# A change to a kernel

A Trainium2 kernel in raw Bass. Each change is traced through the code before it is run; then its result is given, and at the end why.

## The inputs

The reference program's inputs, by name, type and shape:

~~~text
L0_attn_x: float32 [4, 1024, 128]
L0_attn_w_q: float32 [128, 128]
L0_attn_w_k: float32 [128, 128]
L0_attn_w_v: float32 [128, 128]
L0_ffn_wg: float32 [128, 8]
L0_ffn_W: float32 [8, 128, 128]
L0_ffn_b: float32 [8, 128]
L1_attn_Wu: float32 [128, 128]
L1_attn_bu: float32 [128]
L1_attn_Wv: float32 [128, 128]
L1_attn_bv: float32 [128]
L1_attn_W1: float32 [64, 64]
L1_attn_b1: float32 [64]
L1_attn_W2: float32 [64, 64]
L1_attn_b2: float32 [64]
L1_attn_W3: float32 [64, 128]
L1_attn_b3: float32 [128]
L1_attn_Wo: float32 [128, 128]
L1_attn_bo: float32 [128]
L1_ffn_Wg: float32 [128, 8]
L1_ffn_W1: float32 [8, 128, 256]
L1_ffn_b1: float32 [8, 256]
L1_ffn_W2: float32 [8, 256, 128]
L1_ffn_b2: float32 [8, 128]
~~~

## The kernel

This version passes the check below. Parts that the changes do not touch are left out, as marked.

~~~python
from contextlib import ExitStack
import numpy as np
import concourse.bass as bass
from concourse import mybir
F32 = mybir.dt.float32
BF16 = mybir.dt.bfloat16
I32 = mybir.dt.int32
ALU = mybir.AluOpType
ACT = mybir.ActivationFunctionType
X = mybir.AxisListType.X
P = 128
D = 128
B, L = 4, 1024
T = B * L
NT = T // P
J = L // P
# ... lines 17 to 22 left out
UNROLL = 8
# ... lines 24 to 27 left out
KS = (0, 4, 2, 10, 1, 9, 5, 13)
NC = len(KS)
# ... lines 30 to 33 left out
HALF = 2
W = (B // HALF) * D
# ... lines 36 to 47 left out
def dft_matrices():
    t = np.arange(P)
    fw = np.zeros((NC, 4, P, P))
    iv = np.zeros((NC, 4, P, P))
# ... lines 52 to 92 left out
def constants():
    c = np.zeros((P, NCONST), np.float32)
    p = np.arange(P)
    put = lambda name, v: c.__setitem__((slice(None), slice(*CONST[name])), np.broadcast_to(v, (P, CONST[name][1] - CONST[name][0])))
    put("ident", np.eye(P))
    put("before", (p[:, None] < p[None, :]))
    put("mask", np.where(p[None, :] > p[:, None], -1e38, 0.0))
    e = np.arange(E)
    put("rank", np.repeat(E - e, NT))
    put("e_cap", np.repeat(e * CAP, NT))
    put("carry", np.tile(np.arange(NT) > 0, E))
    t = np.arange(L, dtype=np.float32).reshape(J, P).T
    put("decay", 0.5 * np.exp(np.float32(-0.01) * t))
    put("minus_half", -0.5)
    put("tile_no", np.repeat(np.arange(TILES1), E))
    token = np.arange(T).reshape(NT, P).T
    c = c.view(np.int32)
    for name, v in (("token", token), ("token2", 2 * token), ("token2b", 2 * token + 1)):
        c[:, slice(*CONST[name])] = v
    return c.view(np.float32)
R0_REL, R0_OH, R0_CUM = 2, 6, 11
R1_REL, R1_M2, R1_OH, R1_CUM = 17, 22, 27, 33
RAD_F = 22
N_FILL = (TILES0 + TILES1 + NT) // 8
N_L1W = 2 + E + 4
# ... lines 118 to 124 stand in the diff
ADD_AT = 21
W1_RING = 4
RING = (16, 12)
POOL_SUMS = (2, 5)
LAYER_TURNS = 16 * TILES0 // RING[0]
def turn(l, n):
    return 16 * (n // RING[l] + 1) + l * LAYER_TURNS
def projections_at(n):
    at = {1: [(0, 1)]}
    for b in range(1, B):
        at[J * b - 4] = [(b, 0)]
# ... lines 136 to 152 stand in the diff
            return ([("yt", 4 * h + k)] if k < 4 else []) + ([("wo", 4 * h + k - 1)] if k else [])
    return []
def two_layer_kernel(nc, x_in, cst_in, rope_in, fw_in, iv_in, pe_in, wqk_in, wvg_in, w0_in, b0_in,
                     fsmall_in, wv_in, wu_in, wg1_in, bvuo_in, wo_in,
                      w1_in, b1_in, w2_in, b2_in, out):
    ctx = ExitStack()
    with ctx:
        def sb(name, shape, dt=F32):
            return ctx.enter_context(nc.sbuf_tensor(name, shape, dt))
        def ps(name, shape):
            return ctx.enter_context(nc.psum_tensor(name, shape, F32))
        def sem(name):
            return ctx.enter_context(nc.semaphore(name))
        slots0 = nc.dram_tensor("slots0", (SLOTS0, ROWW), F32, kind="Internal").ap()
        slots1 = nc.dram_tensor("slots1", (SLOTS1, ROWW), F32, kind="Internal").ap()
        moe0 = nc.dram_tensor("moe0", (T, D), F32, kind="Internal").ap()
        moe1 = nc.dram_tensor("moe1", (2 * T, D), F32, kind="Internal").ap()
        xres = sb("xres", [P, NT, D])
        row = sb("row", [P, NT, ROWW])
        xT = sb("xT", [P, T])
        cst = sb("cst", [P, NCONST])
        identb = sb("identb", [P, P], BF16)
        beforeb = sb("beforeb", [P, P], BF16)
        maskb = sb("maskb", [P, P], BF16)
        onesb = sb("onesb", [P, P], BF16)
# ... lines 178 to 188 left out
        mats = sb("mats", [P, NC, 4, P])
        hspec = sb("hspec", [P, NC, 2, D])
# ... lines 191 to 197 left out
        ys = sb("ys", [P, UNROLL, D])
        xsT = sb("xsT", [P, 2, P])
        hT = sb("hT", [P, 2, 2, P])
# ... lines 201 to 203 left out
        xsT0 = [hT[:, :, :, :].rearrange("p n f q -> p (n f q)"), late[:, 0:GROUP * P]]
# ... lines 205 to 242 left out
        negmax = part(NT)
        rsum = part(NT)
        rrec = part(NT)
        y0 = part(J * D, "p (j d) -> p j d", d=D)
        qk = [part(2 * L, "p (a m) -> p a m", a=2) for _ in range(2)]
        rtmp = part(2 * 512, "p (a m) -> p a m", a=2)
        prob = [part(L) for _ in range(2)]
        pT = [part(L, "p (j q) -> p j q", q=P) for _ in range(2)]
        hx, ht = (w1[:, :, :].rearrange("p e h -> p (e h)")[:, n * L:(n + 1) * L] for n in range(2))
        hg, pe_sb = (w2[:, :, :].rearrange("p e h -> p (e h)")[:, n * L:(n + 1) * L] for n in range(2))
        fw_small = w1r[:, :, :].rearrange("p n h -> p (n h)")[:, 0:2 * FO + D + 2]
        filt_v, filt_spec = ys, hspec
        filt_pm = hx.rearrange("p (a j w) -> p a j w", a=2, w=D)
        filt_ej = ht[:, 0:4 * D].rearrange("p (s x w) -> p s x w", s=2, w=D)
        filt_uv = hg[:, 0:4 * D].rearrange("p (s a w) -> p s a w", s=2, w=D)
        f1w, f2w = fw_small[0:FO, 0:FO], fw_small[0:FO, FO:2 * FO]
        f3w = fw_small[0:FO + 1, 2 * FO:2 * FO + D]
        f1b, f2b = fw_small[0:FO, 2 * FO + D:2 * FO + D + 1], fw_small[0:FO, 2 * FO + D + 1:2 * FO + D + 2]
        place[0] = 0
        uu = part(NT * D, "p (i d) -> p i d", d=D)
        vv = [part(J * W, "p (j w) -> p j w", w=W) for _ in range(HALF)]
        spec0 = part(NC * 2 * W)
        spec = [a.rearrange("p (c a w) -> p c a w", a=2, w=W) for a in (spec0, xT[:, :])]
        yT = spec0
        moe_back = [a[:, n * 1024:(n + 1) * 1024].rearrange("p (i k d) -> p i k d", k=2, d=D)
# ... lines 268 to 274 stand in the diff
        w0_rows = w0[:, :, :].rearrange("p e d -> p (e d)")[:, 0:4 * ROWW].rearrange("p (n w) -> p n w", w=ROWW)
        row_slots = [[xs[:, m, :] for m in range(UNROLL)] + [a[:, m, :] for m in range(RING[l] - UNROLL)]
                     for l, a in enumerate((w1r_rows, w0_rows))]
        S = [ps(f"psS{n}", [P, 2, 512]) for n in range(2)]
        TP = [ps(f"psT{n}", [P, 512]) for n in range(2)]
        O = [ps(f"psO{n}", [P, 512]) for n in range(2)]
        SB = [S[0][:, 0, :], S[0][:, 1, :], S[1][:, 0, :], S[1][:, 1, :]]
        TO = [TP[0][:, :], TP[1][:, :], O[0][:, :], O[1][:, :]]
        def col(name, shape=None, **kw):
            a = cst[:, CONST[name][0]:CONST[name][1]]
            return a.rearrange(shape, **kw) if shape else a
        def ei(a):
            return a[:, :, :].rearrange("p e i -> p i e")
        def flat(a):
            return a[:, :, :].rearrange("p e i -> p (e i)")
        def over_e(a):
            return a[:, :].unsqueeze(1).to_broadcast([P, E, NT])
        ident = col("ident")
        x_loaded = [sem(f"x_loaded{g}") for g in range(B)]
        cst_loaded = sem("cst_loaded")
        w_a_loaded = sem("w_a_loaded")
        filt_loaded = sem("filt_loaded")
        fw_loaded = sem("fw_loaded")
        rope_loaded = sem("rope_loaded")
        moe0_w_loaded = sem("moe0_w_loaded")
        l1_w_loaded = sem("l1_w_loaded")
        b2_loaded = sem("b2_loaded")
        iv_loaded = [sem(f"iv_loaded{c}") for c in range(NC)]
# ... lines 303 to 329 left out
        hspec_done = sem("hspec_done")
        rt = sem("rt")
# ... lines 332 to 355 left out
        e_h = sem("e_h")
# ... lines 357 to 362 left out
        uv_taken = sem("uv_taken")
# ... lines 364 to 369 left out
        rad = sem("rad")
        x_full = sem("x_full")
        pmul = sem("pmul")
        x_free = sem("x_free")
        y_ready = sem("y_ready")
        b_full = sem("b_full")
        b_free = sem("b_free")
        conv_done = sem("conv_done")
        yt_full = sem("yt_full")
        yt_free = sem("yt_free")
        wo_full = sem("wo_full")
        wo_done = sem("wo_done")
        back_loaded = [sem(f"back_loaded{n}") for n in range(NT // 4)]
        gated2 = sem("gated2")
        out_a = sem("out_a")
        out_ready = sem("out_ready")
        pool_gated = sem("pool_gated")
        pool_added = sem("pool_added")
        out_ready_pool = sem("out_ready_pool")
        stored = sem("stored")
        T_USES, O_USES = [], []
        for n in range(NT):
            T_USES += [("p", n, c) for c in range((n % J + 4) // 4)]
            if n == FILT_RADIX_AT - 1:
                T_USES += [("h", 0), ("h", 1)]
            if n in (FILT_DFT_AT, FILT_DFT_AT + 1):
                T_USES += [("f", 2 * (n - FILT_DFT_AT) + u) for u in range(2)]
            if n:
                O_USES.append(("o", n - 1))
# ... lines 399 to 405 stand in the diff
        O_USES += [("o", NT - 1), ("g", B - 1)]
        T_AT = {use: u for u, use in enumerate(T_USES)}
        O_AT = {use: u for u, use in enumerate(O_USES)}
        SECOND = [n for n in range(NT) if n % J >= 4]
        def t_bank(*use):
            return TP[T_AT[use] % 2]
        def o_bank(*use):
            return O[O_AT[use] % 2]
        def pt_full_at(n, c):
            return sum(use[0] == "p" for use in T_USES[:T_AT[("p", n, c)] + 1])
        def wait_emptied(eng, uses, u):
            if u < 2:
                return
            kind, n, *c = uses[u - 2]
            if kind == "p":
                eng.wait_ge(*((pt_dve, SECOND.index(n) + 1) if c[0] else (pt_act, n + 1)))
            else:
                if kind == "t":
                    n += 2 * B
# ... lines 425 to 431 stand in the diff
            C_USES.append(("wo", 4 * h + 3))
        C_AT = {use: u for u, use in enumerate(C_USES)}
        def c_bank(*use):
            return SB[2 + C_AT[use] % 2]
        def wait_c_emptied(eng, *use):
            if C_AT[use] >= 2:
                kind, n = C_USES[C_AT[use] - 2]
                eng.wait_ge({"inv": b_free, "yt": yt_free, "wo": wo_done}[kind], n + 1)
        S_USES = [("pr", 0), ("pr", 1), ("s", 0)]
        for n in range(NT):
            for b, h in projections_at(n):
                S_USES += [("pr", 4 * b + 2 * h + u) for u in range(2)]
            if n + 1 < NT:
                S_USES.append(("s", n + 1))
        LAST_S, seen = {}, {}
        for use in S_USES:
            slot = use[1] % 2 if use[0] == "s" else (use[1] + 1) % 2
            LAST_S[use] = seen.get(slot)
            seen[slot] = use
        def wait_sent_back(eng, l, n):
            eng.wait_ge(sent_back[n % RING[l]], turn(l, n))
        def wait_hidden(eng, n):
            eng.wait_ge(e_hd if n % 2 else e_ha, n // 2 + 1)
        def radix_forward(eng, steps, count, v, a, pm_, ej_, uv_):
# ... lines 456 to 520 left out
        def _(sp):
            xv = x_in.rearrange("b (j p) d -> b p j d", p=P)
            for g in range(B):
                sp.dma_start(xres[:, J * g:J * (g + 1), :], xv[g]).then_inc(x_loaded[g], 16)
                if g == 0:
                    sp.dma_start(cst[:, :], cst_in).then_inc(cst_loaded, 16)
                    sp.dma_start(wvg, wvg_in).then_inc(w_a_loaded, 16)
            sp.dma_start(mats[:, :, :, :], fw_in).then_inc(fw_loaded, 16)
            sp.dma_start(wqk, wqk_in).then_inc(rope_loaded, 16)
            sp.dma_start(rope, rope_in).then_inc(rope_loaded, 16)
            sp.dma_start(w0[:, :, :], w0_in).then_inc(moe0_w_loaded, 16)
            sp.dma_start(y0.rearrange("p j d -> p (j d)"), b0_in.rearrange("e d -> (e d)").partition_broadcast(P)).then_inc(moe0_w_loaded, 16)
            sp.dma_start(b2[:, :, :].rearrange("p e d -> p (e d)"), b2_in.rearrange("e d -> (e d)").partition_broadcast(P)).then_inc(b2_loaded, 16)
            sp.dma_start(bias[:, :], bvuo_in.partition_broadcast(P)).then_inc(b2_loaded, 16)
            sp.wait_ge(fill_ready, 2)
            for dst, n in ((slots0, TILES0), (slots1, TILES1)):
                for i in range(0, n, 8):
                    sp.dma_start(dst[i * P:(i + 8) * P, :].rearrange("(i p) w -> p i w", p=P),
                                 xs[:, :, :]).then_inc(prefilled, 16)
            for i in range(0, NT, 8):
                sp.dma_start(moe0[i * P:(i + 8) * P, :].rearrange("(i p) w -> p i w", p=P),
                             xs[:, :, 0:D]).then_inc(prefilled, 16)
            def expert_rows(l, src, n_tiles):
                for m, slot in enumerate(row_slots[l]):
                    sp.dma_start(slot, src[m * P:(m + 1) * P, :]).then_inc(xs_loaded[m], 16)
                with sp.Fori(1, n_tiles // RING[l]) as it:
                    for m, slot in enumerate(row_slots[l]):
                        sp.wait_ge(sent_back[m], it * 16 + l * LAYER_TURNS)
                        n = it * RING[l] + m
                        sp.dma_start(slot, src[bass.ds(n * P, P), :]).then_inc(xs_loaded[m], 16)
            sp.wait_ge(rad_f, RAD_F)
            for a, b in ((w1[:, :, 0:H1], w1_in.rearrange("e d h -> d e h")), (w1[:, :, H1:H1 + 2], b1_in),
                         (w2[:, :, :].rearrange("p e (f o) -> p e f o", f=2), w2_in.rearrange("e (f p) o -> p e f o", p=P)),
                         (wv[:, :], wv_in), (wu[:, :], wu_in), (wg1[:, :], wg1_in), (wo[:, :], wo_in)):
                for e in (range(E) if b.ndim == 4 else [None]):
                    sp.dma_start(a if e is None else a[:, e], b if e is None else b[:, e]).then_inc(l1_w_loaded, 16)
            sp.wait_ge(prefilled, 16 * N_FILL)
            sp.wait_ge(sent0, 16 * NT)
            expert_rows(0, slots0, TILES0)
            for m in range(RING[0]):
                sp.wait_ge(sent_back[m], LAYER_TURNS)
            for g in range(B):
                if g:
# ... lines 564 to 570 stand in the diff
            expert_rows(1, slots1, TILES1)
            for m in range(RING[1]):
                sp.wait_ge(sent_back[m], LAYER_TURNS + 16 * (TILES1 // RING[1]))
            sp.wait_ge(wo_done, NT // 4)
            for q in range(NT // 4):
                sp.dma_start(moe_back[q], moe1[q * 1024:(q + 1) * 1024, :].rearrange(
                    "(i p k) d -> p i k d", p=P, k=2)).then_inc(back_loaded[q], 16)
            ov = out.rearrange("b (j p) d -> p (b j) d", p=P)
            for q in range(NT // 4):
                if q in POOL_SUMS:
                    sp.wait_ge(out_ready_pool, POOL_SUMS.index(q) + 1)
                else:
                    sp.wait_ge(out_ready, q - sum(r < q for r in POOL_SUMS) + 1)
                sp.dma_start(ov[:, 4 * q:4 * q + 4, :], xres[:, 4 * q:4 * q + 4, :]).then_inc(stored, 16)
            sp.wait_ge(stored, 16 * (NT // 4))
        @block.gpsimd
        def _(pool):
            pool.memset(xs[:, :, 0:D], 0.0).then_inc(fill_ready, 1)
            pool.memset(xs[:, :, D:ROWW].bitcast(I32), 1 << 24).then_inc(fill_ready, 1)
            pool.memset(onesb[:, :], 1.0).then_inc(ones_done, 1)
            pool.memset(ones8[:, :], 1.0).then_inc(ones_done, 1)
            pool.wait_ge(cst_loaded, 16)
            ids = row[:, :, D:ROWW].rearrange("p i w -> p (i w)").bitcast(I32)
            pool.tensor_copy(ids, col("token").bitcast(I32)).then_inc(ids_done, 1)
            def inverse_std(k, a=0, n=J):
                g = slice(J * (k % B) + a, J * (k % B) + a + n)
# ... lines 597 to 605 left out
            def send_back(l, n, dst, bound):
# ... lines 607 to 609 left out
                pool.indirect_dma_start(
                    dst[:, :], bass.IndirectOffsetOnAxis(ap=row_slots[l][m][:, D:ROWW].bitcast(I32), axis=0),
                    ys[:, n % UNROLL, :], None, bounds_check=bound, oob_is_err=False).then_inc(sent_back[m], 16)
# ... lines 613 to 641 left out
            for g in range(B):
                tiles = slice(J * g, J * g + J)
                if g < B - 1:
# ... lines 645 to 651 left out
                else:
                    inverse_std(B + g, 0, J // 2)
                    inverse_std(B + g, J // 2, J // 2)
                    break
                inverse_std(B + g)
                pool.wait_ge(rstd_done, J * (B + g + 1))
# ... lines 658 to 686 left out
        def _(act):
# ... lines 688 to 690 left out
            for o, name in ((identb, "ident"), (beforeb, "before"), (maskb, "mask")):
                act.activation(o[:, :], col(name), ACT.Copy).then_inc(casts_done, 1)
            def take_transposes(k0):
                for u in range(2):
                    act.wait_ge(tr_full, k0 + u + 1)
                    act.activation(xT[:, 512 * ((k0 + u) % 8):512 * ((k0 + u) % 8) + 512], TP[u][:, :],
                                   ACT.Copy).then_inc(tr_free, 1)
            def take_values(g):
                take_transposes(2 * g)
                for u in range(4):
# ... lines 701 to 704 left out
                    act.activation(vsb[:, i:i + 2, :], pv[:, :, 0:D], ACT.Copy)
                    act.activation(lg[:, :, i:i + 2].rearrange("p e i -> p i e"), pv[:, :, D:VGW],
                                   ACT.Copy).then_inc(vg_free, 1)
# ... lines 708 to 719 left out
            for g in range(B):
                take_values(g)
            filter_layer(1)
            act.wait_ge(rt, R0_REL)
            act.activation(flat(expl), flat(rel), ACT.Exp).then_inc(rt_exp, 1)
            filter_tanh(1)
            def filter_values():
                act.wait_ge(f_full, 3)
                for j in range(J):
                    act.activation(filt_v[:, j, :], t_bank("h", j // 4)[:, (j % 4) * D:(j % 4) * D + D], ACT.Copy,
                                   scale=col("decay")[:, j:j + 1]).then_inc(filt_v_done, 1)
            def filter_spectrum(u):
                act.wait_ge(fs_full, u + 1)
                act.activation(hspec[:, 2 * u:2 * u + 2, :, :].rearrange("p c a d -> p (c a d)"),
                               t_bank("f", u)[:, :], ACT.Copy).then_inc(fs_free, 1)
            def filter_class0():
                act.wait_ge(fs_free, 4)
                for a in range(2):
                    act.activation(hspec0[:, a, :, :], hspec[:, 0, a, :].unsqueeze(1).to_broadcast([P, 2, D]),
                                   ACT.Copy).then_inc(hspec_done, 1)
                act.wait_ge(hspec_done, 2)
                act.activation(hspec0[0:1, 1, :, :], hspec0[0:1, 1, :, :], ACT.Copy, scale=0.0).then_inc(hspec_done, 1)
                act.activation(hspec0[0:1, 0, 1, :], hspec[0:1, 0, 1, :], ACT.Copy).then_inc(hspec_done, 1)
            def split_bias(k):
# ... lines 744 to 746 left out
                act.activation(biasb[PARTS[k], :], bias[PARTS[k], :], ACT.Copy).then_inc(split_done, 1)
# ... lines 748 to 756 left out
            def take_pt(n):
# ... lines 758 to 761 left out
                act.activation(pT[n % 2][:, 0:k, :].rearrange("p j q -> p (j q)"), t_bank("p", n, 0)[:, 0:k * P],
                               ACT.Copy).then_inc(pt_act, 1)
            def norm_rows(g, third):
                act.wait_ge(nbias_done, g + 1)
                for i in range(J * g + 3 * third, J * g + min(3 * third + 3, J)):
                    act.activation(row[:, i, 0:D], xres[:, i, :], ACT.Identity, bias=nbias[:, i:i + 1],
                                   scale=rstd[:, i:i + 1]).then_inc(xn_done, 1)
            def take_gates(g):
                for u in (2 * g, 2 * g + 1):
                    act.wait_ge(tr_full, 2 * B + u + 1)
                    act.activation(xT[:, 512 * u:512 * u + 512], t_bank("t", u)[:, :], ACT.Copy).then_inc(tr_free, 1)
                act.wait_ge(g_full, g + 1)
                act.activation(lg[:, :, J * g:J * g + J].rearrange("p e i -> p i e"),
                               o_bank("g", g)[:, 0:J * E].rearrange("p (i e) -> p i e", e=E), ACT.Copy).then_inc(lg1_done, 1)
            exp_rows(0)
            for n in range(NT):
                take_pt(n)
                if n + 1 < NT:
                    exp_rows(n + 1)
                if n == FILT_RADIX_AT - 1:
                    filter_values()
                if n in (FILT_DFT_AT, FILT_DFT_AT + 1):
                    for u in range(2):
                        filter_spectrum(2 * (n - FILT_DFT_AT) + u)
                if n == FILT_DFT_AT + 2:
                    filter_class0()
                if 0 <= n - SPLIT_AT < 2 * len(PARTS) and (n - SPLIT_AT) % 2 == 0:
                    split_bias((n - SPLIT_AT) // 2)
# ... lines 790 to 796 stand in the diff
                        act.wait_ge(e_y[0], e - 1)
                    act.activation(xsT0[e % 2], t_bank("x", e)[:, :], ACT.Copy).then_inc(e_xT[0], 1)
            def take_projection(u):
                act.wait_ge(uvg_full, u + 1)
                q = u % 8
                b, j = divmod(4 * q, J)
                o = vv[b // 2][:, j:j + 4, (b % 2) * D:(b % 2 + 1) * D] if u < 8 else uu[:, 4 * q:4 * q + 4, :]
                act.activation(o, SB[u % 4].rearrange("p (t d) -> p t d", d=D), ACT.Copy).then_inc(uv_taken, 1)
            take_projection(0)
            take_projection(1)
            take_gates(B - 1)
            take_projection(2)
            act.wait_ge(rt, R1_REL)
            act.activation(flat(expl), flat(rel), ACT.Exp).then_inc(rt_exp, 1)
            take_projection(3)
            act.wait_ge(rt, R1_M2)
            act.activation(em2[:, :], m2[:, :], ACT.Exp).then_inc(rt_exp, 1)
            for u in range(4, 16):
                take_projection(u)
# ... lines 816 to 826 stand in the diff
                if n >= W1_RING:
                    act.wait_ge(e_h, n - W1_RING + 1)
                    wait_hidden(act, n - W1_RING)
                act.activation(w1r[:, n % W1_RING, :], w1[:, bass.ds(e, 1), :].rearrange("p e h -> p (e h)"),
                               ACT.Copy).then_inc(e_w1, 1)
            def take_rows(n):
                act.wait_ge(e_t[1], n + 1)
                if n >= 2:
                    act.wait_ge(e_h, n - 1)
                act.activation(xsT[:, n % 2, :], TP[n % 2][:, 0:P], ACT.Copy).then_inc(e_xT[1], 1)
            def hidden(n):
                act.wait_ge(e_h, n + 1)
                if n >= 2:
                    act.wait_ge(e_y[1], n - 1)
                for f in range(2):
                    last = act.activation(hT[:, n % 2, f, :], S[0][:, n % 2, f * P:(f + 1) * P], ACT.Relu,
                                          bias=w1r[:, n % W1_RING, H1 + f:H1 + f + 1])
                last.then_inc(e_ha, 1)
            act.wait_ge(expert_ready, 1)
            for n in range(-3, TILES1):
                if n + 3 < TILES1:
                    copy_w1(n + 3)
                if 0 <= n + 2 < TILES1:
                    take_rows(n + 2)
                if 0 <= n + 1 < TILES1 and n % 2:
                    hidden(n + 1)
                for kind, k in conv_pe_at(n):
                    if kind == "inv":
                        take_inverse(k)
                    if kind == "yt":
                        take_y(k)
            for q in range(NT // 4):
                act.wait_ge(back_loaded[q], 16)
                for t in range(4):
                    i = 4 * q + t
                    last = act.activation(moe_back[q][:, t, 1, :], moe_back[q][:, t, 1, :], ACT.Copy,
                                          scale=gate2[:, i:i + 1])
                last.then_inc(gated2, 1)
        @block.tensor
        def _(pe):
            def mm(o, lhsT, rhs, start=True, stop=True):
                return pe.matmul(o, lhsT, rhs, start=start, stop=stop)
            def transpose_tokens(k):
                for u in range(2):
                    n = 2 * k + u
                    if n >= 2:
                        pe.wait_ge(tr_free, n - 1)
                    for q in range(4):
                        i = 4 * (n % 8) + q
                        pe.wait_ge(xn_done, NT * (k // B) + i + 1)
# ... lines 877 to 888 left out
            def routing_counts(k):
                pe.wait_ge(rt, (R0_OH, R1_OH)[k])
                if k:
                    pe.wait_ge(lg1_done, B)
# ... lines 893 to 910 left out
            def dft(o, a, c, s):
                for n in range(2):
                    mm(o[n], mats[:, c, 2 * n, :], a[:, 0, :], stop=False)
                    last = mm(o[n], mats[:, c, 2 * n + 1, :], a[:, 1, :], start=False)
                last.then_inc(s, 1) if s else None
            def filter_spectrum(u):
                pe.wait_ge(fw_loaded, 16)
                pe.wait_ge(rad_f, RAD_F)
                wait_emptied(pe, T_USES, T_AT[("f", u)])
                for c in (2 * u, 2 * u + 1):
                    o = t_bank("f", u)[:, 256 * (c % 2):256 * (c % 2) + 256].rearrange("p (a w) -> p a w", a=2)
                    dft([o[:, 0, :], o[:, 1, :]], filt_spec[:, c, :, :], c, fs_full if c % 2 else None)
# ... lines 923 to 957 left out
            def weigh_values(n):
# ... lines 959 to 961 left out
                for j in range(i + 1):
                    if j == 4:
                        pe.wait_ge(pt_dve, SECOND.index(n) + 1)
                    last = mm(o_bank("o", n)[:, 0:D], pT[n % 2][:, j, :], vsb[:, b * J + j, :], start=j == 0, stop=j == i)
                last.then_inc(o_full, 1)
            def gates(g):
                for u in (2 * g, 2 * g + 1):
                    wait_emptied(pe, T_USES, T_AT[("t", u)])
                    for q in range(4):
                        pe.wait_ge(xn_done, NT + 4 * u + q + 1)
                        last = pe.transpose(t_bank("t", u)[:, q * P:(q + 1) * P], row[:, 4 * u + q, 0:D], ident)
                    last.then_inc(tr_full, 1)
                pe.wait_ge(l1_w_loaded, 16 * N_L1W)
                wait_emptied(pe, O_USES, O_AT[("g", g)])
                for i in range(J * g, J * g + J):
                    pe.wait_ge(tr_free, 2 * B + i // 4 + 1)
                    last = mm(o_bank("g", g)[:, (i % J) * E:(i % J) * E + E], xT[:, i * P:(i + 1) * P], wg1[:, :])
                last.then_inc(g_full, 1)
# ... lines 980 to 986 left out
            def expert0_out(e):
# ... lines 988 to 990 left out
                for t in range(GROUP):
                    last = mm(o_bank("y", e)[:, t * D:(t + 1) * D], xsT0[e % 2][:, t * P:(t + 1) * P], w0[:, e, :])
# ... lines 993 to 997 left out
            for g in range(B):
                transpose_tokens(g)
                values_and_gates(g)
            pe.wait_ge(casts_done, 3)
            pe.wait_ge(ones_done, 2)
            filter_layer(1)
            pe.wait_ge(vg_free, 16)
            routing_counts(0)
            pe.wait_ge(rope_loaded, 32)
            pe.wait_ge(f_act, 4)
            project(0, 0)
            pe.wait_ge(rt, R0_CUM)
            scores(0)
            for n in range(NT):
                for b, h in projections_at(n):
                    project(b, h)
                if n + 1 < NT:
                    scores(n + 1)
                transpose_probs(n)
                if n == FILT_RADIX_AT - 1:
                    filter_layer(2)
                if n in (FILT_DFT_AT, FILT_DFT_AT + 1):
                    for u in range(2):
                        filter_spectrum(2 * (n - FILT_DFT_AT) + u)
                if n:
                    weigh_values(n - 1)
                for e in expert0_at(n):
                    expert0_rows(e)
# ... lines 1026 to 1032 stand in the diff
                    pe.wait_ge(uv_taken, u - 3)
                o = SB[u % 4]
                for t in range(4):
                    i = 4 * (u % 8) + t
                    mm(o[:, t * D:(t + 1) * D], pickb[0:96, :], biasb[0:96, (BV_AT, BU_AT)[u // 8]:(BV_AT, BU_AT)[u // 8] + D],
                       stop=False)
                    last = mm(o[:, t * D:(t + 1) * D], xT[:, i * P:(i + 1) * P], (wv, wu)[u // 8][:, :], start=False)
                last.then_inc(uvg_full, 1)
            pe.wait_ge(exp_done, NT)
            pe.wait_ge(split_done, len(PARTS))
            pe.wait_ge(pick_done, 4)
            for u in range(4):
                project_vu(u)
            gates(B - 1)
            routing_counts(1)
            for u in range(4, 16):
# ... lines 1049 to 1080 stand in the diff
                wait_c_emptied(pe, "yt", q)
                for t in range(4):
                    b, j = divmod(4 * q + t, J)
                    last = pe.transpose(c_bank("yt", q)[:, t * P:(t + 1) * P],
                                        vv[b // 2][:, j, (b % 2) * D:(b % 2 + 1) * D], ident)
                last.then_inc(yt_full, 1)
            def project_y(q):
                pe.wait_ge(yt_free, q + 1)
                wait_c_emptied(pe, "wo", q)
                for t in range(4):
                    i = 4 * q + t
                    o = c_bank("wo", q)[:, t * D:(t + 1) * D]
                    mm(o, pickb[0:96, :], biasb[0:96, BO_AT:BO_AT + D], stop=False)
                    last = mm(o, yT[:, i * P:(i + 1) * P], wo[:, :], start=False)
                last.then_inc(wo_full, 1)
            def expert_rows(n):
                pe.wait_ge(xs_loaded[n % RING[1]], turn(1, n))
                if n >= 2:
                    pe.wait_ge(e_xT[1], n - 1)
                pe.transpose(TP[n % 2][:, 0:P], row_slots[1][n % RING[1]][:, 0:D], ident).then_inc(e_t[1], 1)
            def expert_hidden(n):
                pe.wait_ge(e_xT[1], n + 1)
                pe.wait_ge(e_w1, n + 1)
                if n >= 2:
                    wait_hidden(pe, n - 2)
# ... lines 1106 to 1117 left out
            for n in range(-2, TILES1):
# ... lines 1119 to 1124 left out
                for kind, k in conv_pe_at(n):
                    {"inv": inverse, "yt": transpose_y, "wo": project_y}[kind](k)
        @block.vector
        def _(dve):
            tt, stt, ts = dve.tensor_tensor, dve.scalar_tensor_tensor, dve.tensor_scalar
            def norm_stats(k):
                g = k % B
                if k < B:
# ... lines 1133 to 1138 left out
            def norm_rows(k, a=0, n=J):
                g = k % B
# ... lines 1141 to 1144 left out
            def norms(k0):
                norm_stats(k0)
                for k in range(k0 + 1, k0 + B):
                    norm_stats(k)
                    norm_rows(k - 1)
                norm_rows(k0 + B - 1)
            n_rt = [0]
            def rstep(ins):
                ins.then_inc(rt, 1)
                n_rt[0] += 1
                dve.wait_ge(rt, n_rt[0])
# ... lines 1156 to 1170 left out
            n_rad = [0]
            def did(ins):
                ins.then_inc(rad, 1)
                n_rad[0] += 1
                return n_rad[0]
            def after(step):
                dve.wait_ge(rad, step)
            def radix_inverse(a, v):
                p_, m_ = pm[:, 0], pm[:, 1]
                v01_45 = v.rearrange("p (s h x) w -> p s h x w", s=2, h=2)[:, :, 0]
                did(tt(ej[:, :, 0], a[:, 4], a[:, 5], ALU.add))
                yield
                s2 = did(tt(uv[:, :, 0], a[:, 6], a[:, 7], ALU.add))
# ... lines 1184 to 1199 left out
                did(stt(ej[:, 0, 1], a[:, 5, 1], TAU, a[:, 5, 0], ALU.mult, ALU.add))
                yield
                did(stt(ej[:, 1, 1], a[:, 5, 0], -TAU, a[:, 5, 1], ALU.mult, ALU.add))
                yield
                did(stt(uv[:, 0, 1], a[:, 7, 0], -TAU, a[:, 7, 1], ALU.mult, ALU.add))
                yield
                s12 = did(stt(uv[:, 1, 1], a[:, 7, 1], -TAU, a[:, 7, 0], ALU.mult, ALU.subtract))
# ... lines 1207 to 1212 left out
                did(tt(v01_45, ej[:, :, :], uv[:, :, :], ALU.add))
                yield
                s16 = did(tt(ej[:, :, :], ej[:, :, :], uv[:, :, :], ALU.subtract))
# ... lines 1216 to 1225 left out
                s21 = did(tt(m_[:, 3], m_[:, 3], ej[:, 0, 1], ALU.add))
                yield
                did(stt(m_[:, 2], ej[:, 0, 0], RC, m_[:, 2], ALU.mult, ALU.add))
                yield
                s23 = did(stt(p_[:, 2:4], ej[:, 1], RC, p_[:, 2:4], ALU.mult, ALU.add))
# ... lines 1231 to 1235 left out
                did(tt(ej[:, 0], p_[:, 0:2], m_[:, 0:2], ALU.add))
                yield
                s26 = did(tt(ej[:, 1], p_[:, 0:2], m_[:, 0:2], ALU.subtract))
# ... lines 1239 to 1244 left out
                did(tt(v01_45, v01_45, ej[:, :, :], ALU.add))
                after(n_rad[0])
# ... lines 1247 to 1305 left out
            def expert0_bias(e):
# ... lines 1307 to 1310 left out
                tt(ys[:, GROUP * (e % 2):GROUP * (e % 2 + 1), :], o_bank("y", e)[:, :].rearrange("p (t d) -> p t d", d=D),
                   y0[:, e, :].unsqueeze(1).to_broadcast([P, GROUP, D]), ALU.add).then_inc(e_ys[0], 1)
            def add_experts(i):
                g, j = divmod(i, J)
# ... lines 1315 to 1325 left out
            filter_radix = radix_forward(dve, rad_f, [0], filt_v, filt_spec, filt_pm, filt_ej, filt_uv)
            row_max(0)
            for n in range(NT):
# ... lines 1329 to 1339 left out
                if FILT_RADIX_AT <= n < FILT_DFT_AT:
                    for _ in range(RAD_F // (FILT_DFT_AT - FILT_RADIX_AT) + 1):
                        next(filter_radix, None)
# ... lines 1343 to 1349 left out
                if n >= ADD_AT and (n - ADD_AT) % 3 == 0 and (n - ADD_AT) // 3 < B - 1:
# ... lines 1351 to 1362 left out
                if n == NT - 1:
                    norm_rows(2 * B - 1, 0, J // 2)
# ... lines 1365 to 1371 left out
            norm_rows(2 * B - 1, J // 2, J // 2)
            dve.wait_ge(lg1_done, B)
# ... lines 1374 to 1377 left out
            rstep(tt(score[:, :, :], score[:, :, :], over_e(m2), ALU.subtract))
            rstep(stt(flat(score), flat(score), 0.0, col("rank"), ALU.is_ge, ALU.mult))
            rstep(dve.tensor_reduce(best[:, :], ei(score), X, ALU.max))
            rstep(tt(oh2[:, :, :], score[:, :, :], over_e(best), ALU.is_equal))
            rstep(tt(flat(ohb), flat(oh1), flat(oh2), ALU.add))
            assert n_rt[0] == R1_OH, n_rt
            dve.wait_ge(rt_exp, 3)
            inverse_sum(gate1)
            rstep(tt(gate2[:, :], em2[:, :], gate1[:, :], ALU.mult))
            earlier_tokens(1)
            assert n_rt[0] == R1_CUM, n_rt
            rstep(ts(cnt_i[:, :], cum[:, :, NT - 1], float(P - 1), None, ALU.add))
            rstep(ts(cnt_t[:, :], cnt_i[:, :], 7, None, ALU.arith_shift_right))
            rstep(dve.tensor_copy(ntile[:, :], cnt_t[:, :]))
            dve.wait_ge(ones_done, 2)
            rstep(dve.tensor_tensor_scan(ctile[:, :], ones8[:, :], ntile[:, :], 0.0, ALU.mult, ALU.add))
            rstep(tt(base[:, :], ctile[:, :], ntile[:, :], ALU.subtract))
            rstep(stt(score[:, :, :], base[:, :].unsqueeze(2).to_broadcast([P, E, NT]), float(P), score[:, :, :],
                      ALU.mult, ALU.add))
            for o, onehot, m in ((slot1, oh1, m1), (slot2, oh2, m2)):
                rstep(tt(flat(rel), flat(score), flat(onehot), ALU.mult))
                rstep(dve.tensor_reduce(m[:, :], ei(rel), X, ALU.add))
                dve.tensor_copy(o[:, :], m[:, :]).then_inc(slot1_ready, 1)
            rstep(tt(ecmp[:, :, :], ctile[0:1, :].unsqueeze(1).to_broadcast([1, TILES1, E]),
# ... lines 1402 to 1418 stand in the diff
                    h_ = hspec0[:, a, :, :].unsqueeze(2) if c == 0 else hspec[:, c, a, :].unsqueeze(1)
                    o_ = t_[a].rearrange("p a w -> p (a w)").rearrange(x_, **kw)
                    tt(o_, SB[u % 4].rearrange(x_, **kw), h_.to_broadcast(shape), ALU.mult).then_inc((pmul, x_free)[a], 1)
                dve.wait_ge(pmul, u + 1)
                dve.wait_ge(x_free, u + 1)
# ... lines 1424 to 1429 stand in the diff
                    dve.wait_ge(b_free, NC * (hf + 1))
                    yield from radix_inverse(spec[hf], vv[hf])
                    for b in range(2 * hf, 2 * hf + 2):
                        v_ = vv[hf][:, :, (b % 2) * D:(b % 2 + 1) * D]
                        tt(v_, v_, uu[:, J * b:J * b + J, :], ALU.mult).then_inc(conv_done, 1)
                        yield
            def add_y(q):
                dve.wait_ge(wo_full, q + 1)
                r_ = xres[:, 4 * q:4 * q + 4, :]
                tt(r_, c_bank("wo", q).rearrange("p (t d) -> p t d", d=D), r_, ALU.add).then_inc(wo_done, 1)
            def expert1_hidden(n):
                dve.wait_ge(e_h, n + 1)
                if n >= 2:
                    dve.wait_ge(e_y[1], n - 1)
                for f in range(2):
                    last = ts(hT[:, n % 2, f, :], S[0][:, n % 2, f * P:(f + 1) * P],
                              w1r[:, n % W1_RING, H1 + f:H1 + f + 1], 0.0, ALU.add, ALU.max)
                last.then_inc(e_hd, 1)
            def expert1_out(n):
                m = n % UNROLL
                e = dve.value_load(expert[0:1, n:n + 1], min_val=0, max_val=E - 1)
                if n >= UNROLL:
                    wait_sent_back(dve, 1, n - UNROLL)
                dve.wait_ge(e_y[1], n + 1)
                tt(ys[:, m, :], O[n % 2][:, 0:D], b2[:, bass.ds(e, 1), :].rearrange("p e d -> p (e d)"),
# ... lines 1455 to 1458 left out
            for n in range(-1, TILES1):
# ... lines 1460 to 1463 left out
                for _ in range(conv_dve_at(n)):
                    next(back)
# ... lines 1466 to 1468 left out
            assert next(back, None) is None
# ... lines 1470 to 1479 left out
def kernel(**inputs):
# ... lines 1481 to 1517 left out
    aps.append(nc.dram_tensor("out", (B, L, D), F32, kind="ExternalOutput").ap())
    two_layer_kernel(nc, *aps)
    return run_bass_kernel_spmd(nc, [arrays], core_ids=[0]).results[0]["out"]
~~~

## The check

Each version is built for the chip and then run in the instruction-level simulator with its race detector on. The run must end, and the outputs must be finite and agree with the reference within bounds. A version can fail by a data race, a semaphore race, a deadlock, NaN or inf, wrong values, a read of memory that it has not written, or a refusal by the build. The simulator fills memory that was never written with NaN and refuses most reads of bytes that still belong to an earlier tile.

## Change 1, to the kernel above

~~~diff
--- before.py
+++ after.py
@@ -118,7 +118,7 @@
 FILT_RADIX_AT, FILT_DFT_AT = 3, 6
 SPLIT_AT = 9
 ROWS_AT = 22
-GATES_AT = 25
+GATES_AT = (27, 30, 31)
 PARTS = (slice(0, 96), slice(32, 64), slice(64, 96), slice(64, 96))
 MOE0_FROM = 8
 GROUP = CAP // P
@@ -136,17 +136,19 @@
         at[J * b - 2] = [(b, 1)]
     return at.get(n, [])
 def gates_at(n):
-    return n in range(GATES_AT, GATES_AT + 3 * (B - 1), 3)
+    return n in GATES_AT
 def expert0_at(n):
     return [n - MOE0_FROM] if 0 <= n - MOE0_FROM < E else []
 BV_AT, BU_AT, BO_AT = 0, D, 2 * D
 NBIAS = 3 * D
+RADIX_PIECES = 3
+INV_BEFORE = 12
 N_BACK = 31
 def conv_dve_at(n):
     return 1 if 0 <= n < HALF * N_BACK else 0
 def conv_pe_at(n):
-    if 0 <= n < NC:
-        return [("inv", NC + n)]
+    if 0 <= n < 2 * NC - INV_BEFORE:
+        return [("inv", INV_BEFORE + n)]
     for h in range(HALF):
         k = n - (N_BACK * (h + 1) + 1)
         if 0 <= k <= 4:
@@ -268,7 +270,8 @@
                     for a in (spec0, xT) for n in range(4)]
         pmf = part(8 * W)
         pm = pmf.rearrange("p (a j w) -> p a j w", a=2, w=W)
-        prod = pmf.rearrange("p (n a w) -> p n a w", n=4, w=W)
+        prod = [[a.rearrange("p (a w) -> p a w", w=W) for a in pair] for pair in (
+            (ys[:, 0:4, :].rearrange("p m d -> p (m d)"), ys[:, 4:8, :].rearrange("p m d -> p (m d)")), xsT0)]
         ej = part(4 * W, "p (s x w) -> p s x w", s=2, w=W)
         uv = part(4 * W, "p (s a w) -> p s a w", s=2, w=W)
         w1r_rows = w1r[:, :, :].rearrange("p n h -> p (n h)").rearrange("p (n w) -> p n w", w=ROWW)
@@ -399,7 +402,7 @@
             T_USES += [("x", e) for e in expert0_at(n)]
             O_USES += [("y", e) for e in expert0_at(n - 1)]
             if gates_at(n):
-                g = (n - GATES_AT) // 3
+                g = GATES_AT.index(n)
                 T_USES += [("t", 2 * g), ("t", 2 * g + 1)]
                 O_USES.append(("g", g))
         T_USES += [("t", 2 * B - 2), ("t", 2 * B - 1)]
@@ -425,7 +428,7 @@
                 if kind == "h":
                     n = 4 * n + 3
                 eng.wait_ge({"h": filt_v_done, "x": e_xT[0], "f": fs_free, "t": tr_free, "g": lg1_done, "o": o_done, "y": e_ys[0]}[kind], n + 1)
-        C_USES = [("inv", v) for v in range(NC, 2 * NC)]
+        C_USES = [("inv", v) for v in range(INV_BEFORE, 2 * NC)]
         for h in range(HALF):
             for q in range(4 * h, 4 * h + 4):
                 C_USES += [("yt", q)] + ([("wo", q - 1)] if q > 4 * h else [])
@@ -564,7 +567,7 @@
                     sp.wait_ge(y0_used, J * g)
                 sp.dma_start(y0, moe0[g * L:(g + 1) * L, :].rearrange("(j p) d -> p j d", p=P)).then_inc(y0_loaded, 16)
             for c in range(NC):
-                sp.wait_ge(x_full, 2 * c + 2)
+                sp.wait_ge(x_full, NC + c + 1)
                 sp.dma_start(mats[:, c, :, :], iv_in[:, c * 4 * P:(c + 1) * 4 * P]).then_inc(iv_loaded[c], 16)
             for s in sent1:
                 sp.wait_ge(s, 16 * NT // 2)
@@ -790,7 +793,7 @@
                 if ROWS_AT <= n < ROWS_AT + 3 * (B - 1):
                     norm_rows(*divmod(n - ROWS_AT, 3))
                 if gates_at(n):
-                    take_gates((n - GATES_AT) // 3)
+                    take_gates(GATES_AT.index(n))
                 for e in expert0_at(n):
                     act.wait_ge(e_t[0], e + 1)
                     if e >= 2:
@@ -816,11 +819,11 @@
             def take_inverse(v):
                 act.wait_ge(b_full, v + 1)
                 act.activation(spec[v // NC][:, v % NC, :, :].rearrange("p a w -> p (a w)"),
-                               TO[v % 4] if v < NC else c_bank("inv", v), ACT.Copy).then_inc(b_free, 1)
+                               TO[v % 4] if v < INV_BEFORE else c_bank("inv", v), ACT.Copy).then_inc(b_free, 1)
             def take_y(q):
                 act.wait_ge(yt_full, q + 1)
                 act.activation(yT[:, 512 * q:512 * q + 512], c_bank("yt", q), ACT.Copy).then_inc(yt_free, 1)
-            for v in range(NC):
+            for v in range(INV_BEFORE):
                 take_inverse(v)
             def copy_w1(n):
                 e = act.value_load(expert[0:1, n:n + 1], min_val=0, max_val=E - 1)
@@ -1026,7 +1029,7 @@
                 for e in expert0_at(n - 1):
                     expert0_out(e)
                 if gates_at(n):
-                    gates((n - GATES_AT) // 3)
+                    gates(GATES_AT.index(n))
             weigh_values(NT - 1)
             def project_vu(u):
                 if u >= 4:
@@ -1049,32 +1052,32 @@
                 project_vu(u)
             pe.wait_ge(uv_taken, 16)
             def forward(u):
-                if u < 2:
-                    pe.wait_ge(rad, RAD_F * (u + 1))
+                if u % NC == 0:
+                    pe.wait_ge(rad, RAD_F * (u // NC + 1))
                 if u >= 4:
                     pe.wait_ge(x_free, u - 3)
-                dft([SB[u % 4][:, 0:W], SB[u % 4][:, W:2 * W]], spec[u % 2][:, u // 2, :, :], u // 2, x_full)
+                dft([SB[u % 4][:, 0:W], SB[u % 4][:, W:2 * W]], spec[u // NC][:, u % NC, :, :], u % NC, x_full)
             def inverse(v):
                 hf, c = divmod(v, NC)
-                pe.wait_ge(y_ready, 2 * c + hf + 1)
+                pe.wait_ge(y_ready, v + 1)
                 pe.wait_ge(iv_loaded[c], 16)
-                if v >= NC:
+                if v >= INV_BEFORE:
                     wait_c_emptied(pe, "inv", v)
                 elif v >= 4:
                     pe.wait_ge(b_free, v - 3)
-                o = TO[v % 4] if v < NC else c_bank("inv", v)
+                o = TO[v % 4] if v < INV_BEFORE else c_bank("inv", v)
                 dft([o[:, 0:W], o[:, W:2 * W]], spec[hf][:, c, :, :], c, b_full)
             LAG = 3
-            for c in range(NC + LAG):
-                if c < NC:
-                    forward(2 * c)
-                    forward(2 * c + 1)
-                if c == LAG:
-                    pe.wait_ge(rt, R1_CUM)
-                if c >= LAG:
-                    inverse(c - LAG)
+            for c in range(NC):
+                forward(c)
+            pe.wait_ge(rt, R1_CUM)
+            for v in range(INV_BEFORE + LAG):
+                if v < NC:
+                    forward(NC + v)
+                if v >= LAG:
+                    inverse(v - LAG)
             pe.wait_ge(x_free, 2 * NC)
-            pe.wait_ge(b_free, NC)
+            pe.wait_ge(b_free, INV_BEFORE)
             def transpose_y(q):
                 if q % 4 == 0:
                     pe.wait_ge(conv_done, 2 * (q // 4) + 2)
@@ -1402,17 +1405,12 @@
                      cst[0:1, CONST["tile_no"][0]:CONST["tile_no"][1]].rearrange("p (n e) -> p n e", e=E), ALU.is_le))
             rstep(dve.tensor_reduce(ecnt[:, :], ecmp[:, :, :], X, ALU.add))
             ts(expert[:, :], ecnt[:, :], float(E - 1), None, ALU.min).then_inc(expert_ready, 1)
-            for hf in range(HALF):
-                dve.wait_ge(uv_taken, 4 if hf == 0 else 16)
-                for _ in radix_forward(dve, rad, n_rad, vv[hf], spec[hf], pm, ej, uv):
-                    pass
-            dve.wait_ge(hspec_done, 4)
-            for u in range(2 * NC):
-                c, hf = divmod(u, 2)
+            def product(u):
+                hf, c = divmod(u, NC)
                 dve.wait_ge(x_full, u + 1)
                 if u >= 2:
                     dve.wait_ge(y_ready, u - 1)
-                t_ = [prod[:, 2 * (u % 2) + a] for a in range(2)]
+                t_ = prod[u % 2]
                 for a in range(2):
                     shape, x_ = ([P, 2, 2, D], "p (a b d) -> p a b d") if c == 0 else ([P, 4, D], "p (a d) -> p a d")
                     kw = dict(a=2, d=D) if c == 0 else dict(d=D)
@@ -1424,6 +1422,16 @@
                 y = spec[hf][:, c]
                 tt(y[:, 0], t_[0][:, 0], t_[1][:, 1], ALU.subtract)
                 tt(y[:, 1], t_[0][:, 1], t_[1][:, 0], ALU.add).then_inc(y_ready, 1)
+            dve.wait_ge(uv_taken, 4)
+            for _ in radix_forward(dve, rad, n_rad, vv[0], spec[0], pm, ej, uv):
+                pass
+            dve.wait_ge(hspec_done, 4)
+            dve.wait_ge(uv_taken, 16)
+            second = radix_forward(dve, rad, n_rad, vv[1], spec[1], pm, ej, uv)
+            for u in range(2 * NC):
+                product(u)
+                for _ in range(RADIX_PIECES):
+                    next(second, None)
             def convolution_back():
                 dve.wait_ge(y_ready, 2 * NC)
                 for hf in range(HALF):
~~~

### Trace

1. The hunks in order:
- `GATES_AT` goes from 25/28/31 to 27/30/31, and `gates_at` becomes a membership test.
- New constants are `RADIX_PIECES = 3` and `INV_BEFORE = 12`. `conv_pe_at` now gives `("inv", 12 + n)` for n = 0..3.
- `prod` leaves `pmf`. `prod[0]` becomes two halves of `ys`. `prod[1]` becomes `xsT0`, that is all of `hT` plus `late[:, 0:GROUP*P]`.
- `T_USES`/`O_USES` index gates by `GATES_AT.index(n)`, and `C_USES` starts at inverse 12.
- SP loads `mats[:, c]` after `x_full >= NC + c + 1`.
- ACT takes gates by index and takes inverses 0..11 before the expert loop.
- PE runs forward 0..7 for half 0, then forward 8..15 with inverses lagging by three. `b_free` is awaited to 12.
- DVE wraps the product in `product(u)` with half-major numbering, and interleaves the second radix with the products.

2. Gates. ACT `norm_rows(*divmod(n - ROWS_AT, 3))` runs at n = 22..30, so group 0 ends at 24, group 1 at 27 and group 2 at 30. Gates at 27, 30 and 31 each come after their rows. PE's loop order remains t after x, and g after o and y, as in the tables. At the end O_USES reads o29, g1, o30, g2, o31, g3. Gate 2 reuses g1's bank and waits `lg1_done >= 2`, and o31 waits for o30. ACT reaches `take_gates(2)` at n = 31 after `take_pt(31)`. Projections stop at n = 22, so `xT` is free. No cycle appears.

3. Forward transforms. Does forward 8 see a finished second radix? `RADIX_PIECES` gives 3 × 8 = 24 calls after products 0..7. The filter radix also gets 22 // 3 + 1 = 8 calls on each of three tiles, 24 in all, and must reach `RAD_F = 22` for `sp.wait_ge(rad_f, RAD_F)`. The same generator thus reaches 22 here, and `rad` reaches 44 before product 8. PE's forward 8 waits for 44. Products 0..7 need only forward 0..7, and forward 4 waits `x_free >= 1` from product 0. No deadlock.

4. Radix data. Half 0 waits `uv_taken >= 4`. The second generator starts after `uv_taken >= 16`, so `vv[1]` is filled and the matmuls reading `xT` (now `spec[1]`) have completed. `pm` is no longer shared with the products. Product semaphores `pmul`, `x_free` and `y_ready` are separate from `rad`, so the shared count is not disturbed.

5. Matrices. The last forward read of `mats[:, c]` is u = 8 + c, which brings `x_full` to 9 + c, exactly the new wait. At v = 3 PE has issued forward 11 and does inverse 0, which needs `iv_loaded[0]`, released by forward 8. The last pre-loop trip, v = 14, does inverse 11, needing `y_ready >= 12`.

6. PSUM. Forwards use `SB[u % 4]` with `x_free >= u - 3`. Inverses 0..11 use `TO[v % 4]` with `b_free >= v - 3`. Before the expert loop, `b_free >= 12` empties TP and O, and `x_free >= 16` empties the S banks. Inverses 12 and 13 take SB[2] and SB[3]; 14 waits `b_free >= 13` and 15 waits 14. The expert hidden rows use `S[0]`, SB[0] and SB[1]. No bank is shared. ACT takes 12..15 at the same n as PE issues them.

7. Return half. `convolution_back` waits `y_ready` 16, then `b_free` 8 and 16. Inverses 12..15 are issued at n = 0..3 and half 1 starts near n = 31. DVE's wait at n = 0 is met by PE work issued earlier, since ACT took 0..11 already.

8. Size and early life of the new product buffers. W = 256, so each factor needs 512 floats. `ys[:, 0:4, :]` is 4 × 128 = 512, and `hT` is 2 × 2 × 128 = 512. `late` already serves as a 512-wide `xsT0` slot. Are layer-0 send-backs from `ys` finished? SP waits `sent_back[m] >= LAYER_TURNS` on every slot before the `y0` loads that layer 0's additions consume, which puts them ahead. Where `late` is declared and who else names it are left out.

9. Late life of `ys`. `expert1_out(0)` is on DVE, behind the products in the same queue, and waits `e_y[1]`. PE's path to that passed `x_free >= 16`. Product 14, the last reader of `ys`, lies ahead of product 15's multiplies in DVE's strict FIFO. This closes.

10. Late life of `hT`. Who orders the last product's reads before the experts write `hT`? Product 15 uses `prod[1]`, so `t_[0]` is `hT`. It multiplies with increments `(pmul, x_free)[a]`, then runs `tt(y[:, 0], t_[0][:, 0], t_[1][:, 1], ...)` and `tt(y[:, 1], t_[0][:, 1], t_[1][:, 0], ...).then_inc(y_ready, 1)`. Both read `hT`, and both come after the sixteenth `x_free`. Of the product's own semaphores, only `y_ready >= 16` shows that they have finished.

11. The first expert write is on ACT: at n = -1, `n % 2` is 1, so `hidden(0)` writes `hT[:, 0, f, :]`. That is the first 256 columns, `t_[0][:, 0]`, which the first tt reads. `hidden(0)` waits only `e_h >= 1`; the `e_y[1]` wait is for n >= 2. ACT's earlier waits reach `b_full >= 12`, hence `y_ready >= 12`.

12. Does `e_h` carry the missing edge? PE's `expert_hidden(0)` waits `e_xT[1] >= 1` and `e_w1 >= 1`. Before the loop PE has `x_free >= 16`, `b_free >= 12` and, through inverse 11, `y_ready >= 12`. The wait for 16 sits in inverse 15, issued at n = 3. `e_w1` comes from ACT after `expert_ready`, which DVE signals before the products. `xs_loaded` comes from SP, whose last printed waits before those loads are `x_full` to 16 and `sent1`; neither implies `y_ready` 16. DVE's own `y_ready >= 16` wait in `convolution_back` orders nothing on ACT. Some Pool and PE loop lines are left out, but no printed line supplies the edge.

13. Previously the products lived in `pmf`, which the ACT expert rows do not touch, so `x_free >= 16` was enough for the PSUM banks. The move into `hT` adds a cross-engine write-after-read. The Trainium skill's architecture page says engines run in parallel and meet only through semaphores, so queue position on DVE gives ACT nothing.

14. Weighing. Gates, radix pace, matrices, PSUM rotation and the `ys` half all close. The `hT` half does not: ACT's `hidden(0)` against DVE's final reads in product 15 has no ordering in the printed lines. In time the experts' chain may usually arrive later, so values would probably be right, but a race detector should report the unordered pair. The forecast is a data race on `hT`, with doubt from the omitted waits.

Verdict before the run: it fails with a data race (chance of passing: 35 in 100).

### Result

The version failed with a data race.

~~~text
RaceCondition: Single-core race (core 0)
WRITE(hT) without proper synchronization with prior op READ(hT) which is DVE instruction #562, but this WRITE is only synchronized with DVE instructions through #561.
Prior Instruction I-8517 : DVE TensorTensor wait:S[x_free]>=16 out=[dt.float32@xT_set+3584:[[4096, 128], [1, 256]]] in=[dt.float32@hT_set:[[512, 128], [1, 256]], dt.float32@late_set+256:[[576, 128], [1, 256]]] op=AluOpType.subtract 
Current Instruction I-1832 : ACT Activation wait:S[e_h]>=1 out=[dt.float32@hT_set:[[512, 128], [1, 128]]] in=[dt.float32@psS0_set:[[1024, 128], [1, 128]], dt.float32@w1r_set+256:[[1032, 128], [1, 1]], 1, 0] func=ActivationFunctionType.Relu 
~~~

## Trying a fix

Steps 10 to 12 found this: DVE #562 is product 15's `y[:, 0]` subtract reading `hT`; I-1832 is ACT's `hidden(0)`, ordered only through #561. `y_ready >= 16` must precede `e_h`. PE's pre-loop wait supplies it to ACT and to DVE's `hT` and `ys` writes.

~~~diff
--- before.py
+++ after.py
@@ -1078,4 +1078,5 @@
                     inverse(v - LAG)
             pe.wait_ge(x_free, 2 * NC)
+            pe.wait_ge(y_ready, 2 * NC)
             pe.wait_ge(b_free, INV_BEFORE)
             def transpose_y(q):
~~~

The sixteenth `y_ready` follows both final product reads on DVE, and PE's later `e_h` carries that order to `hidden(0)`. All sixteen forwards are issued before the new wait, and product 15 needs nothing from the expert loop, so no cycle appears. The wait adds no storage. What remains is a race that the first stop hid, likeliest on `late`, whose other uses are left out. Chance of passing: 87 in 100.

The patched version passed the check.

The pass confirms that PE's `y_ready >= 16` wait supplies the missing order; the patched version was not run on a chip. It cures the fault and keeps the whole change. PE's first expert transposes can no longer overlap product 15's closing subtract and add, though they do not touch `hT`; a wait on ACT before the expert loop would spare them. No race on `late` appeared. The `ys` writes were already covered, as step 9 found.

## Why change 1 failed

A write must be ordered after earlier reads of the same bytes on another engine. This rule comes from the message and the code. A semaphore raised by a multiply does not cover the subtract and the add that follow it.

In the original kernel the products lay in `pmf`, so this access did not exist.

The Trainium skill's architecture overview calls unsynchronised access by parallel engines a real hazard, so the order is missing on a chip too. Whether the transposes, copies and matmuls before `e_h` usually hide it was not run.

The trace in hindsight. Steps 10 to 12 decided it, and they hold. The message settles step 12's doubt about left-out lines: none of them supplied the order.

Steps 8 and 12 rested partly on left-out lines, for `late` and for the Pool and PE loops. The pass of the patched version leaves no fault reported there. Step 14's remark that values would probably be right is a guess, not run. The trace named no second fault, and none appeared.

To carry over. When scratch for a product moves into a buffer that another engine writes later, check that its write is ordered after the last read, by its own wait or through another engine's, and not only after an earlier semaphore such as the one that frees the PSUM bank.
